# A change to a kernel

A Trainium2 kernel in raw Bass. Each change is traced through the code before it is run; then its result is given, and at the end why.

## The inputs

The reference program's inputs, by name, type and shape:

~~~text
L0_attn_a_x: float32 [4, 512, 128]
L0_attn_a_W: float32 [400, 128]
L0_attn_b_Wi: float32 [128, 128]
L0_attn_b_Wf: float32 [128, 128]
L0_attn_b_Wg: float32 [128, 128]
L0_attn_b_conv_i: float32 [128, 4]
L0_attn_b_conv_f: float32 [128, 4]
L0_attn_b_g_norm_weight: float32 [128]
L0_attn_b_Wo: float32 [128, 128]
L0_ffn_gate_w: float32 [8, 128]
L0_ffn_expert_bias: float32 [8]
L0_ffn_w1: float32 [8, 128, 352]
L0_ffn_w2: float32 [8, 352, 128]
L0_ffn_w3: float32 [8, 128, 352]
~~~

## The kernel

This version passes the check below. Parts that the changes do not touch are left out, as marked.

~~~python
from contextlib import ExitStack
import concourse.bass as bass
from concourse import mybir
F32 = mybir.dt.float32
BF16 = mybir.dt.bfloat16
I32 = mybir.dt.int32
U32 = mybir.dt.uint32
ALU = mybir.AluOpType
ACT = mybir.ActivationFunctionType
AX = mybir.AxisListType
ADD, SUB, MUL = ALU.add, ALU.subtract, ALU.mult
P = 128
B, T, C = 4, 512, 128
NT = B * T // P
# ... lines 15 to 17 left out
GH = 4
NG = H // GH
GROUPS = B * NG
NE, HID = 8, 352
# ... lines 22 to 43 left out
def block_at(r, i, j):
    if i == j:
        return PLAN.index(("diag", r)), P * j
    if j == 1:
        return PLAN.index(("mid", r - r % 2)), 256 * (r % 2) + P * (i - 2)
    u = PLAN.index(("far", r))
    return (u, P * (i - 1)) if j == 0 else (u, 384)
def build(nc, x, W, Wi, Wf, Wg, conv_i, conv_f, gnw, Wo, gate_w, ebias, w1, w2, w3, out):
# ... lines 52 to 55 left out
    gates_d = nc.dram_tensor("gates", [B, 2, 3, H, T], BF16, kind="Internal").ap()
    yr_d = [nc.dram_tensor(f"token_out{m}", [(HT * TOPK + JOBS) * P, C], F32, kind="Internal").ap() for m in range(4)]
    with ExitStack() as ctx:
# ... lines 59 to 83 left out
        xt = sb("xt", [P, NT, C])
# ... lines 85 to 94 left out
        s_x = [sem(f"s_x{b}") for b in range(B)]
# ... lines 96 to 109 left out
        def link(ins, who="dve"):
            count[who] += 1
            engine, done = own[who]
            ins.then_inc(done, 1)
            engine.wait_ge(done, count[who])
# ... lines 115 to 117 left out
        def norm_number(n, b):
            return b if n == 0 else B + NORMS.index((n, b))
# ... lines 120 to 201 left out
        first = sb("first", [P, NE])
# ... lines 203 to 219 left out
        room = sb("room", [P, (2 * B + B) * T])
        qk = room[:, 0:2 * B * T].rearrange("p (n b t) -> p n b t", n=2, b=B)
        gk = room[0:3 * H, 2 * B * T:3 * B * T].bitcast(BF16).rearrange("r (b n t) -> r b n t", b=B, n=2)
# ... lines 223 to 235 left out
        def key_rows_pool(odd):
            g = nc.gpsimd
            if not odd:
                g.wait_ge(s_std, B)
# ... lines 240 to 244 left out
            g.wait_ge(s_vzp, B)
# ... lines 246 to 260 left out
        mx = asb("mx", [P, B, 2])
        mxa = asb("mxa", [P, B, 2])
        most = asb("most", [4, 3])
        mostd = asb("mostd", [4, 3, 4])
        fs = asb("fs", [P, B])
        feps = asb("feps", [P, B])
# ... lines 267 to 270 left out
        Gt = asb("Gt", [P, B, TB, H])
        Ct = asb("Ct", [P, B, TB, H])
        dec = asb("dec", [P, B, NOFF, H])
        rowf = asb("rowf", [P, B, TB, H])
# ... lines 275 to 306 left out
        s_part = sem("s_part")
# ... lines 308 to 328 left out
        s_xa = sem("s_xa")
        BK_S, BK_D, BK_OFF, BK_DIA, BK_T = 0, 4, 5, 6, 7
        GATE_UNITS = ((0,), (1, 2, 3))
        BOUND_UNITS = ((0,), (1,), (2, 3))
# ... lines 333 to 342 left out
        PARTS = 8
        STORES = 16 * 8
        def proj_sync():
            sp = nc.sync
            for b in range(B):
# ... lines 348 to 389 left out
        def rows_of_sync(b, slot, which, first, n, done):
            sp = nc.sync
            src = parts_d[b % 2, which, first:first + n]
            at = first % 8
            for k in range(3):
                to = (QS, KS)[which][24 * k:24 * k + 24, slot, at:at + n, :]
                pieces = src[:, 0:3] if which == 0 else src[:, k:k + 3]
                sp.dma_start(to, pieces.rearrange("h k d t -> (k d) h t")).then_inc(done, 16)
        def first_stack_sync():
            sp = nc.sync
            sp.wait_ge(s_part, 1)
            store_piece_sync(0, 1, 0)
            store_piece_sync(0, 1, 3)
            sp.wait_ge(s_part, 3)
            store_piece_sync(0, 1, 1)
            store_piece_sync(0, 1, 4)
            sp.wait_ge(s_part, 4)
            store_piece_sync(0, 1, 2)
            sp.wait_ge(s_part, 5)
# ... lines 409 to 412 left out
            sp.wait_ge(s_part, 7)
            store_piece_sync(0, 0, 1)
            sp.wait_ge(s_part, PARTS)
# ... lines 416 to 425 left out
        def stack_sync(n):
            sp, b, half, slot = nc.sync, n // 2, n % 2, n % 2
            if half == 0:
                sp.wait_ge(s_part, PARTS * (b + 1))
# ... lines 430 to 448 left out
        def const_pool():
# ... lines 450 to 469 left out
            for b in range(1, B):
# ... lines 471 to 611 left out
                v.wait_ge(s_gTp, 1)
            left = az[:, t].rearrange("p (b i) h -> p b i h", b=nb)
            parts = G3[:, 0:nb]
            link(v.tensor_copy(parts[:, :, :, 0, :], Gt[:, bs]))
            link(v.tensor_tensor(left, Gt[:, bs], parts[:, :, :, 0, :], SUB))
            link(v.tensor_copy(parts[:, :, :, 1, :], left))
            v.tensor_tensor(parts[:, :, :, 2, :], left, parts[:, :, :, 1, :], SUB).then_inc(s_g3, 1)
        def gate_differences_vector(u):
            v = nc.vector
            bs, nb = unit_batches(u), len(GATE_UNITS[u])
            n = 0
            for i in range(1, TB):
                v.tensor_tensor(dec[:, bs, n:n + i, :], bc(Ct[:, bs, i:i + 1, :], [P, nb, i, H]), Gt[:, bs, 0:i, :], SUB)
                n += i
            v.tensor_tensor(rowf[:, bs, 1:TB, :], Gt[:, bs, 1:TB, :], Ct[:, bs, 1:TB, :], SUB).then_inc(s_dif, 1)
        def gate_rows_vector(b):
            v = nc.vector
            v.wait_ge(s_gTp, b + 1)
            v.tensor_copy(gk[:, b, 0, :], ps[0:3 * H, 7, :]).then_inc(s_gT, 1)
            v.wait_ge(s_gT, b + 1)
            v.tensor_scalar(gk[:, b, 1, :], gk[:, b, 0, :], -1.0, None, MUL).then_inc(s_gpart, 1)
        def bound_vector(b, at):
            v = nc.vector
            n = (1, 0)[at]
            v.wait_ge(s_qk, 2 * b + at + 1)
            v.tensor_reduce(mx[:, b, n:n + 1], qk[:, n, b, :], AX.X, ALU.max, apply_absolute_value=True).then_inc(s_mx, 1)
        def bound_most_vector(u):
            v = nc.vector
            n = 2 * len(BOUND_UNITS[u])
            v.wait_ge(s_mxt, u + 1)
            link(v.tensor_reduce(most[0:n, u:u + 1], ps[0:n, BK_M, 0:P], AX.X, ALU.max))
            v.tensor_scalar(mostd[0:n, u, 0:n], ident[0:n, 0:n], most[0:n, u:u + 1], None, MUL).then_inc(s_most, 1)
        def bound_scale_vector(u):
            v = nc.vector
            first, last = BOUND_UNITS[u][0], BOUND_UNITS[u][-1] + 1
            n = 2 * (last - first)
            v.wait_ge(s_mxa, u + 1)
            own, both = fs[:, first:last], mxa[:, first:last, :]
            link(v.tensor_scalar(both.rearrange("p b n -> p (b n)"), ps[:, BK_M, P:P + n], 1e-8, None, MUL))
            link(v.tensor_tensor(own, both[:, :, 0], both[:, :, 1], MUL))
            link(v.tensor_scalar(own, own, 1e-20, 1e30, ALU.max, ALU.min))
            link(v.reciprocal(own, own))
            link(v.tensor_scalar(own, own, 1.25, 1.0, MUL, ALU.min))
            v.tensor_scalar(feps[:, first:last], own, LOG_EPS, None, MUL).then_inc(s_fs, 1)
        def first_parts_vector(b, n, steps=range(4)):
            v = nc.vector
            pt = part[:, b]
            done = PARTS * b + (0 if n else 4)
            scale = fs[:, b:b + 1]
            for step in steps:
                if step:
                    v.wait_ge(s_part, done + step)
                if step == 0 and n == 1:
                    ins = v.tensor_copy(pt[:, 1, 0, :], qk[:, 1, b, :])
                elif step == 0:
                    ins = v.tensor_scalar(pt[:, 0, 0, :], qk[:, 0, b, :], scale, None, MUL)
                elif step == 1 and n == 1:
                    ins = v.tensor_tensor(rest[:, 1, :], qk[:, 1, b, :], pt[:, 1, 0, :], SUB)
                elif step == 1:
                    ins = v.scalar_tensor_tensor(rest[:, 0, :], qk[:, 0, b, :], scale, pt[:, 0, 0, :], MUL, SUB)
                elif step == 2:
                    ins = v.tensor_copy(pt[:, n, 1, :], rest[:, n, :])
                else:
                    ins = v.tensor_tensor(pt[:, n, 2, :], rest[:, n, :], pt[:, n, 1, :], SUB)
                ins.then_inc(s_part, 1)
        def parts_vector(b, step):
            v = nc.vector
            pt = part[:, b % 2]
# ... lines 680 to 686 stand in the diff
                    ins = v.tensor_tensor(rest[:, 1, :], qk[:, 1, b, :], pt[:, 1, 0, :], SUB)
                ins.then_inc(s_part, 1)
            else:
                v.wait_ge(s_part, done + 6)
                v.tensor_tensor(pt[:, n, 2, :], rest[:, n, :], pt[:, n, 1, :], SUB).then_inc(s_part, 1)
        def parts_scalar(b, step):
            a = nc.scalar
            n, k = (step - 1) % 2, step // 5
            if step == 1:
                a.wait_ge(s_store, STORES * (b - 1))
                a.wait_ge(s_fs, bound_unit(b) + 1)
                a.wait_ge(s_qk, 2 * b + 2)
            if k:
                a.wait_ge(s_part, PARTS * b + 4)
                a.activation(part[:, b % 2, n, 1, :], rest[:, n, :], ACT.Copy).then_inc(s_part, 1)
            elif n == 0:
                a.activation(part[:, b % 2, 0, 0, :], qk[:, 0, b, :], ACT.Copy, scale=fs[:, b:b + 1]).then_inc(s_part, 1)
            else:
                a.activation(part[:, b % 2, 1, 0, :], qk[:, 1, b, :], ACT.Copy).then_inc(s_part, 1)
        def decayed_pool(b, n):
            g = nc.gpsimd
            if n == 0:
                g.wait_ge(s_exp, 2 * unit_of(b) + 2)
                g.wait_ge(s_vz, b + 1)
                if b >= 2:
                    g.wait_ge(s_pv, 2 * NG * (b - 1))
            j = OFF[n][1]
            g.tensor_tensor(vp[:, b % 2, n, :, :], va[:, TB * b + j, :, :],
                            bc(dec[:, b, n, :].unsqueeze(2), [P, H, VW]), MUL).then_inc(s_vp, 1)
# ... lines 716 to 722 stand in the diff
        def at(U, offset, stage):
            G, n = divmod(U - offset, PAIRS)
            if 0 <= G < GROUPS and n == 0:
# ... lines 726 to 738 stand in the diff
            if U in X_SLOTS:
                bank_t_turns.append(X_SLOTS[U])
        bank_t_turns.append(X_SLOTS[PAIRS * GROUPS])
        def bank_t_released(what):
            pe, kind = nc.tensor, what[0]
            if kind == "head":
                pe.wait_ge(s_E, what[1] + 1)
            elif kind == "turn":
                pe.wait_ge(s_xT, norm_number(*what[1:]) + 1)
            elif kind == "gate":
                pe.wait_ge(s_sg, what[1] + 1)
            elif kind == "means":
                pe.wait_ge(s_ms, what[1] + 1)
            else:
                pe.wait_ge({"logits": s_rd, "ranks": s_rk, "number": s_id}[kind], what[1] + 1)
        def diff_before(hh):
            return max((h for h in range(hh) if diff_banks[h] == diff_banks[hh]), default=-1)
        def scores_tensor(G, p):
            pe = nc.tensor
            b, g = divmod(G, NG)
            n, half = 2 * b + g // 2, g % 2
            slot = n % 2
            U = PAIRS * G + p
            if p == 0 and G == 0:
                pe.wait_ge(s_early, 16 * 7)
            elif p == 0 and (half == 0 or G == 1):
                pe.wait_ge(s_stack[slot], stacked(n))
            if p == 0:
                if G < 2:
                    pe.wait_ge(s_ones, G + 1)
                pe.wait_ge(s_keys[G % 2], 16 * (GH if G % 2 else 1) * (G // 2 + 1))
            if U >= 2:
                pe.wait_ge(s_A, U - 1)
            for u in (2 * p, 2 * p + 1):
                kind, r = PLAN[u]
                bank = ps[:, BK_S + 2 * (U % 2) + u % 2, :]
                def block(col, width, r, j, t0):
                    h = 4 * half + r
                    return pe.matmul(bank[:, col:col + width], KS[:, slot, h, P * j:P * j + P],
                                     QS[:, slot, h, t0:t0 + width], start=True, stop=True)
                if kind == "diag":
                    for j in range(TB):
                        ins = block(P * j, P, r, j, P * j)
                elif kind == "far":
                    block(0, 384, r, 0, P)
                    ins = block(384, P, r, 2, 3 * P)
                else:
                    block(0, 256, r, 1, 2 * P)
                    ins = block(256, 256, r + 1, 1, 2 * P)
            ins.then_inc(s_S, 1)
            for r in heads_of(p):
                hh = GH * G + r
                if hh == 0:
                    pe.wait_ge(s_vz, B)
                turn = bank_t_turns.index(("head", hh)) if diff_banks[hh] == BK_T else -1
                if turn == 0:
                    pe.wait_ge(s_fs, len(BOUND_UNITS))
                elif turn > 0:
                    bank_t_released(bank_t_turns[turn - 1])
                elif diff_before(hh) >= 0:
                    pe.wait_ge(s_E, diff_before(hh) + 1)
                h = 4 * half + r
                dst = ps[:, diff_banks[hh], :]
                for j in range(TB):
                    pe.matmul(dst[:, P * j:P * j + P], gate_keys(G, r)[:, P * j:P * j + P], QS[:, slot, h, P * j:P * j + P],
                              start=(j == 0), stop=False, skip_group_check=True)
                pe.matmul(dst, identb[:, :], negmask[:, :, :].rearrange("p j t -> p (j t)"), start=False, stop=True,
                          skip_group_check=True).then_inc(s_D, 1)
# ... lines 807 to 821 left out
        def diagonal_sums_tensor(G):
            pe = nc.tensor
            b, g = divmod(G, NG)
            pe.wait_ge(s_PD, GH * (G + 1))
            for j in range(TB):
                for r in range(GH):
                    u, col = block_at(r, j, j)
                    ins = pe.matmul(ps[32 * r:32 * r + VW, BK_DIA, P * j:P * j + P], va[:, TB * b + j, GH * g + r, :],
                                    PP[:, G % 2, u, col:col + P], start=(j == 0), stop=False, skip_group_check=True)
            ins.then_inc(s_pv, 1)
        def turn_sums_tensor(G):
            pe = nc.tensor
            pe.wait_ge(s_O, G + 1)
            for k in range(7):
                bank, at = (BK_OFF, P * k) if k < 3 else (BK_DIA, P * (k - 3))
                ins = pe.transpose(ps[:, bank, at:at + P], OT[:, k, :], ident[:, :])
            ins.then_inc(s_OT, 1)
        def heads_tensor():
            pe = nc.tensor
            pe.wait_ge(s_fill, 64)
            pe.wait_ge(s_const, 8)
            for U in range(LAST):
                if U < PAIRS * GROUPS:
                    scores_tensor(*divmod(U, PAIRS))
                at(U, AT_OFF, off_sums_tensor)
                at(U, AT_DIA, diagonal_sums_tensor)
                at(U, AT_TURN, turn_sums_tensor)
                if U == FRONT['totals']:
                    gate_sums_tensor(1)
                if U in FRONT['rows']:
                    gate_turn_tensor(FRONT['rows'][U])
                if U == FRONT['most']:
                    bound_turn_tensor(2)
                if U == FRONT['scale']:
                    bound_spread_tensor(2)
                prepare_heads_tensor(U)
                if U in TAIL:
                    job_tensor(TAIL.index(U))
        def heads_vector():
            v = nc.vector
            for U in range(LAST):
                if U < PAIRS * GROUPS:
                    v.wait_ge(s_S, U + 1)
                    if U >= 3:
                        v.wait_ge(s_Q, U - 2)
                    bank = BK_S + 2 * (U % 2)
                    v.tensor_scalar(A[:, U % 3, :].bitcast(I32), ps[:, bank:bank + 2, :].rearrange("p k t -> p (k t)").bitcast(I32),
                                    0x7fffffff, None, ALU.bitwise_and).then_inc(s_A, 1)
                at(U, AT_TURN, combine_vector)
                b, k = divmod(U, PAIRS * NG)
                if U == FRONT['totals'] - 1:
                    gate_logs_vector(1)
                if U == FRONT['totals']:
                    gate_totals_vector(1)
                if U == FRONT['parts']:
                    gate_parts_vector(1)
                if U in FRONT['rows']:
                    gate_rows_vector(FRONT['rows'][U])
                if U == FRONT['differences']:
                    gate_differences_vector(1)
                if U in FRONT['bounds']:
                    for n in range(2):
                        bound_vector(FRONT['bounds'][U], n)
                if U == FRONT['most']:
                    bound_most_vector(2)
                if U == FRONT['scale']:
                    bound_scale_vector(2)
                if U in FRONT['clear']:
# ... lines 890 to 899 stand in the diff
        def combine_vector(G):
            v = nc.vector
            b, g = divmod(G, NG)
            v.wait_ge(s_OT, G + 1)
            far, near = (ps[:, bank, :].rearrange("p (k r c) -> p k r c", r=GH, c=32)[:, :, :, 0:VW] for bank in (BK_OFF, BK_DIA))
            hs = slice(GH * g, GH * g + GH)
            v.tensor_tensor(tmp[:], far[:, 0:3], bc(rowf[:, b, 1:TB, hs].unsqueeze(3), [P, 3, GH, VW]), MUL).then_inc(s_Y, 1)
            link(v.tensor_copy(YS[:, 0, hs, :], near[:, 0]))
            v.wait_ge(s_Y, 2 * G + 1)
            v.tensor_tensor(YS[:, 1:TB, hs, :], near[:, 1:4], tmp[:], ADD).then_inc(s_Y, 1)
            v.wait_ge(s_Y, 2 * G + 2)
            if g == NG - 1 and b == B - 1:
                for n in range(3):
                    normal_vector(b, n)
        def normal_vector(b, n):
            v = nc.vector
            if n == 0:
                link(v.reciprocal(rn[:, :, :], YS[:, :, :, HS]))
            if n == 1:
                link(v.tensor_tensor(YS[:, :, :, 0:HS], YS[:, :, :, 0:HS], bc(rn[:, :, :].unsqueeze(3), [P, TB, H, HS]), MUL))
            if n == 2:
                xb = xt[:, TB * b:TB * b + TB, :].rearrange("p t (h d) -> p t h d", h=H)
                v.tensor_tensor(xb, xb, YS[:, :, :, 0:HS], ADD).then_inc(s_xa, 1)
                v.wait_ge(s_xa, b + 1)
        def square_scalar(G, p):
            a = nc.scalar
            U = PAIRS * G + p
            a.wait_ge(s_A, U + 1)
            if p == 0 and G % NG == 0:
                a.wait_ge(s_fs, bound_unit(G // NG) + 1)
            if G >= 2 and p == 0:
                a.wait_ge(s_pv, 2 * (G - 1))
            a.activation(PP[:, G % 2, 2 * p:2 * p + 2, :].rearrange("p k t -> p (k t)"), A[:, U % 3, :], ACT.Square,
                         bias=feps[:, G // NG:G // NG + 1]).then_inc(s_Q, 1)
        def gate_scalar(G, r):
            a = nc.scalar
            hh = GH * G + r
            a.wait_ge(s_D, hh + 1)
            if hh >= 4:
                a.wait_ge(s_PD, hh - 3)
            a.activation(E[:, hh % 4, :], ps[:, diff_banks[hh], :], ACT.Exp).then_inc(s_E, 1)
        def take_sums_scalar(G):
            a = nc.scalar
            a.wait_ge(s_pv, 2 * G + 2)
            if G:
                a.wait_ge(s_OT, G)
            a.activation(OT[:, :, :].rearrange("p k t -> p (k t)"), ps[:, BK_OFF:BK_DIA + 1, :].rearrange("p k t -> p (k t)")[:, P:1024],
                         ACT.Copy).then_inc(s_O, 1)
        def heads_scalar():
            a = nc.scalar
            for U in range(LAST):
                prepare_heads_scalar(U, True)
                if U < PAIRS * GROUPS:
                    G, p = divmod(U, PAIRS)
                    for r in heads_of(p):
                        gate_scalar(G, r)
                    square_scalar(G, p)
# ... lines 957 to 964 stand in the diff
                    job_scalar(TAIL.index(U))
        def heads_pool():
            g = nc.gpsimd
            for G in range(GROUPS):
                for r in range(GH):
                    u = PLAN.index(("diag", r))
                    hh = GH * G + r
                    g.wait_ge(s_E, hh + 1)
                    g.wait_ge(s_Q, PAIRS * G + u // 2 + 1)
                    w = PP[:, G % 2, u, :]
                    g.tensor_tensor(w, w, E[:, hh % 4, :], MUL).then_inc(s_PD, 1)
                    prepare_heads_pool(hh)
                    n = GH * (G % NG) + r - GH - 2
                    if 0 <= n < NOFF and G // NG + 1 < B:
                        decayed_pool(G // NG + 1, n)
        att.close()
        turned = sb("turned", [P, 2, 4, P])
        silu = sb("silu", [P, 2, HID])
        hid = sb("hid", [P, 2, HP])
        ysb = sb("ysb", [P, OUTS, C])
        win = sb("win", [P, 3, C])
        wout = sb("wout", [P, C])
        gn = sb("gn", [P, 1])
        gnh = sb("gnh", [P, 1])
        cw = sb("cw", [P, 2, CONV_K])
        yb = sb("yb", [P, 2, TB, TOPK, C])
        th = sb("th", [P, 2, T])
        fg = sb("fg", [P, 2, T])
        si = sb("si", [P, 2, T])
        sg = sb("sg", [P, 2, T])
        ui = sb("ui", [P, 2, T])
        rec = sb("rec", [P, 2, T])
        osq = sb("osq", [P, 2, T])
        og = sb("og", [P, 2, T])
        msq = sb("msq", [P, B, TB])
        rms = sb("rms", [P, B, TB])
        s_ww = sem("s_ww")
        s_lgp = sem("s_lgp")
        s_rd = sem("s_rd")
        s_re = sem("s_re")
        s_M = sem("s_M")
        s_rank = sem("s_rank")
        s_rk = sem("s_rk")
        s_scaled = sem("s_scaled")
        s_xs = sem("s_xs")
        s_in = sem("s_in")
        s_eq = sem("s_eq")
        s_wts = sem("s_wts")
        s_lane = sem("s_lane")
        s_idp = sem("s_idp")
        s_id = sem("s_id")
        s_job = sem("s_job")
        s_row = [sem(f"s_row{k}") for k in range(ROWS)]
        s_tp = sem("s_tp")
        s_t = sem("s_t")
        s_AB = sem("s_AB")
        s_silu = sem("s_silu")
        s_hid = sem("s_hid")
        s_yp = sem("s_yp")
        s_y = sem("s_y")
        s_ret = [sem(f"s_ret{k}") for k in range(OUTS)]
        s_back = [sem("s_back0"), sem("s_back1")]
        s_xm = sem("s_xm")
        s_wh = sem("s_wh")
        s_tap = sem("s_tap")
        s_cf = sem("s_cf")
        s_fg = sem("s_fg")
        s_ci = sem("s_ci")
        s_gnh = sem("s_gnh")
        s_raw = sem("s_raw")
        s_th = sem("s_th")
        s_si = sem("s_si")
        s_sg = sem("s_sg")
        s_u = sem("s_u")
        s_rec = sem("s_rec")
        s_og = sem("s_og")
        s_sq = sem("s_sq")
        s_ho = sem("s_ho")
        s_ms = sem("s_ms")
        s_rt = sem("s_rt")
# ... lines 1045 to 1057 stand in the diff
        def later(first, scale):
            at = {'add x': (0, 1), 'stats x': (1, 2), 'apply x': (2, 3), 'turn x': (3, 4), 'project': (4, 6), 'taps': (4, 6),
                  'conv f': (4, 7), 'tanh': (5, 8), 'conv i': (5, 8), 'gate': (5, 8), 'silu': (6, 9), 'recur': (6, 9),
                  'squares': (7, 10), 'finish': (8, 10), 'means': (8, 10), 'out': (10, 11),
                  'stats y': (10, 12), 'apply y': (11, 13), 'turn y': (12, 14),
                  'logits': 15, 'softmax': 15, 'exp': 15, 'top': 16, 'first': 16, 'second': 17, 'ranks': 18, 'weigh': 17,
                  'scale': scale, 'slots': 18, 'spread': 19, 'lanes': (19, 20), 'number': 20, 'ids': 20, 'experts': 20,
                  'root x': (-2, -1), 'rms': (6, 8), 'root y': (8, 10)}
            return {k: tuple(n + first for n in slots) if type(slots) is tuple else slots + first for k, slots in at.items()}
        IN_LATER = {1: later(3, (17, 18)), 2: later(1, (18, 19))}
        LAST_SLOT = {0: JOBS, 1: 24, 2: JOBS, 3: JOBS}
        ADDS_IN_LAST = (4, 5)
        X_USES = [("turn", 1, 0), ("turn", 1, 1), ("logits", 0), ("ranks", 0), ("number", 0), ("turn", 1, 2), ("turn", 1, 3),
                  ("logits", 1), ("ranks", 1), ("number", 1)]
        for m in (1, 2):
            X_USES += [("turn", 2, 2 * m - 2), ("turn", 2, 2 * m - 1), ("gate", 2 * m - 2), ("gate", 2 * m - 1), ("means", 2 * m - 2), ("means", 2 * m - 1),
                       ("turn", 3, 2 * m - 2), ("turn", 3, 2 * m - 1), ("logits", m + 1), ("ranks", m + 1), ("number", m + 1)]
        def bank_x_tensor(*which):
            if which in bank_t_turns:
                bank_t_released(bank_t_turns[bank_t_turns.index(which) - 1])
            else:
                bank_t_released(X_USES[X_USES.index(which) - 1])
        def turn_x_tensor(n, b):
            bank_x_tensor("turn", n, b)
            turn_tensor(n, b, BK_X)
        def weights_sync():
            sp = nc.sync
            sp.wait_ge(s_part, PARTS * B)
            sp.wait_ge(s_store, STORES * B)
            sp.dma_start(w13[:, :, 0, 0:HID], w1.rearrange("e c h -> c e h")).then_inc(s_ww, 16)
            sp.dma_start(w13[:, :, 1, 0:HID], w3.rearrange("e c h -> c e h")).then_inc(s_ww, 16)
            for k, (h0, hw) in enumerate(HC):
                sp.dma_start(w2s[0:hw, :, k, :], w2[:, h0:h0 + hw, :].rearrange("e p c -> p e c")).then_inc(s_ww, 16)
        def prepare_tensor(m, stage):
            pe = nc.tensor
            n, hf = 1 + 2 * (m // 2), m % 2
            if stage == "logits":
                pe.wait_ge(s_xT, norm_number(n, 2 * hf + 1) + 1)
                bank_x_tensor("logits", m)
                for i in range(HT):
                    ii = HT * hf + i
                    ins = pe.matmul(ps[:, BK_X, NE * i:NE * i + NE], xT[:, P * ii:P * ii + P], gwT[:, :], start=True, stop=True)
                ins.then_inc(s_lgp, 1)
            if stage == "ranks":
                pe.wait_ge(s_M, m + 1)
                bank_x_tensor("ranks", m)
                flat = chosen[:].rearrange("p t e -> p (t e)")
                pe.matmul(ps[:, BK_X, 0:64], trib[:, :], flat, start=True, stop=True)
                pe.matmul(ps[:, BK_X, 64:128], onesb[:, :], flat, start=True, stop=True).then_inc(s_rank, 1)
            if stage == "number":
                bank_x_tensor("number", m)
                pe.wait_ge(s_in, 2 * (m + 1))
                for r in range(TOPK * HT):
                    if r % HT == 0:
                        pe.wait_ge(s_lane, TOPK * m + r // HT + 1)
                    ins = pe.matmul(ps[:, BK_X, 0:2 * JOBS], inlane[:, r, :], injobid[:, r, :, :].rearrange("p n j -> p (n j)"),
                                    start=(r == 0), stop=(r == TOPK * HT - 1))
                ins.then_inc(s_idp, 1)
        def prepare_scalar(m, stage):
            a = nc.scalar
            if stage == "exp":
                a.wait_ge(s_rd, m + 1)
                a.activation(L8[:], L8[:], ACT.Exp).then_inc(s_re, 1)
            if stage == "high":
                a.wait_ge(s_eq, m + 1)
                a.activation(injobid[:, :, 0, :], injob[:], ACT.Copy, scale=idhi[:, 0:1]).then_inc(s_in, 1)
        def scale_scalar(m, part2):
            a = nc.scalar
# ... lines 1126 to 1131 left out
        def prepare_vector(m, stage):
# ... lines 1133 to 1140 left out
            if stage == "softmax":
# ... lines 1142 to 1148 left out
            if stage == "top":
# ... lines 1150 to 1154 left out
            for k in range(TOPK):
                if stage != ("first", "second")[k]:
# ... lines 1157 to 1166 left out
            if stage == "weigh":
                link(v.tensor_tensor(Q16[:], oh[:], both(L8[:]), MUL))
                v.tensor_reduce(wts[:], Q16[:], AX.X, ADD).then_inc(s_wts, 1)
                v.wait_ge(s_wts, m + 1)
            if stage == "slots":
                v.wait_ge(s_rank, m + 1)
                rank = ps[:, BK_X, 0:64].rearrange("p (t e) -> p t e", e=NE)
                tot = ps[:, BK_X, 64:128].rearrange("p (t e) -> p e t", e=NE)
                link(v.tensor_copy(totE[:], tot))
                link(v.tensor_tensor_scan(cumE[:].rearrange("p e t -> p (e t)"), carry1[:].rearrange("p e t -> p (e t)"),
                                          totE[:].rearrange("p e t -> p (e t)"), 0.0, MUL, ADD))
                link(v.tensor_tensor(cmp16[:], bc(cumE[:, :, HT - 1:HT], [P, NE, HT]), bc(io128[:, :].unsqueeze(1), [P, NE, HT]), ALU.is_gt))
                link(v.tensor_reduce(tiles[:, :], cmp16[:], AX.X, ADD))
                link(v.tensor_tensor_scan(ends[:, :], ones[:, 0:NE], tiles[:, :], 0.0, MUL, ADD))
                link(v.tensor_tensor(first[:, :], ends[:, :], tiles[:, :], SUB))
                link(v.tensor_tensor(cumE[:], cumE[:], totE[:], SUB))
                link(v.scalar_tensor_tensor(cumE[:], bc(first[:, :].unsqueeze(2), [P, NE, HT]), float(P), cumE[:], MUL, ADD))
                v.tensor_tensor(base[:], rank, cumE[:].rearrange("p e t -> p t e"), ADD).then_inc(s_rk, 1)
                v.wait_ge(s_rk, m + 1)
            if stage == "spread":
                link(v.tensor_tensor(Q16[:], oh[:], both(base[:]), MUL))
                link(v.tensor_reduce(slotf[:], Q16[:], AX.X, ADD))
                link(v.tensor_copy(sloti[:], slotf[:]))
                link(v.tensor_scalar(jobi[:], sloti[:], 7, None, ALU.logical_shift_right))
                link(v.tensor_copy(jobof[:], jobi[:]))
                link(v.scalar_tensor_tensor(lane[:], jobof[:], -float(P), slotf[:], MUL, ADD))
            if stage == "spread2":
                flat = jobof[:].rearrange("p k t -> p (k t)")
                wide = [P, TOPK * HT, JOBS]
                v.tensor_tensor(injob[:], bc(iojob[:, :].unsqueeze(1), wide), bc(flat.unsqueeze(2), wide), ALU.is_equal).then_inc(s_eq, 1)
                v.wait_ge(s_eq, m + 1)
                v.tensor_tensor(injobid[:, :, 1, :], injob[:], bc(idlo[:].rearrange("p k t -> p (k t)").unsqueeze(2), wide), MUL).then_inc(s_in, 1)
            for k in range(TOPK):
                if stage != f"lanes{k}":
                    continue
                half = [P, HT, P]
                v.tensor_tensor(inlane[:, HT * k:HT * k + HT, :], bc(iolane[:, :].unsqueeze(1), half),
                                bc(lane[:, k, :].unsqueeze(2), half), ALU.is_equal).then_inc(s_lane, 1)
            if stage == "ids":
                v.wait_ge(s_idp, m + 1)
                link(v.tensor_copy(idh[:, :], ps[:, BK_X, 0:JOBS]))
                link(v.tensor_tensor(idf[:, :], ps[:, BK_X, JOBS:2 * JOBS], idh[:, :], ADD))
                link(v.scalar_tensor_tensor(padf[:, :], idf[:, :], 0.0, idpad[:, :], ALU.is_equal, MUL))
                link(v.scalar_tensor_tensor(idf[:, :], idf[:, :], -float(TOPK * HT), padf[:, :], ADD, ADD))
                link(v.tensor_copy(id_out[:, hf, :], idf[:, :]))
                v.tensor_scalar(id_in[:, hf, :], idf[:, :], float(TOPK * HT * P - 1), None, ALU.min).then_inc(s_id, 1)
            if stage == "experts":
                link(v.tensor_tensor(cmpj[:], bc(iojob[:, :].unsqueeze(2), [P, JOBS, NE]), bc(ends[:, :].unsqueeze(1), [P, JOBS, NE]), ALU.is_ge))
                link(v.tensor_reduce(jobf[:, :], cmpj[:], AX.X, ADD))
                link(v.tensor_scalar(jobf[:, :], jobf[:, :], float(NE - 1), None, ALU.min))
                v.tensor_copy(job_expert[:, hf, :], jobf[:, :]).then_inc(s_job, 1)
        VECTOR_STAGES = ("softmax", "top", "first", "second", "weigh", "slots", "spread", "spread2", "lanes0", "lanes1", "ids", "experts")
        def prepare_heads_tensor(U):
            for b in range(3):
                if U == IN_HEADS[f"turn{b}"]:
                    turn_x_tensor(1, b)
            for stage in ("logits", "ranks", "number"):
                if U == IN_HEADS[stage]:
                    prepare_tensor(0, stage)
        def prepare_heads_scalar(U, exp):
            if exp and U == IN_HEADS["exp"]:
                prepare_scalar(0, "exp")
            if exp and U == IN_HEADS["high"] + 1:
                prepare_scalar(0, "high")
            for b in range(3):
                if not exp and U in IN_HEADS[f"apply{b}"]:
                    norm_scalar(b, IN_HEADS[f"apply{b}"].index(U))
            for k in range(2):
# ... lines 1235 to 1241 stand in the diff
                if U == IN_HEADS[f"sums{b}"]:
                    norm_sums(1, b)
                if U == IN_HEADS[f"moments{b}"]:
                    norm_moments(1, b)
            for stage in VECTOR_STAGES:
                if U == IN_HEADS[stage]:
                    prepare_vector(0, stage)
        def prepare_heads_pool(hh):
            if hh in ROOTS_IN_HEADS:
                norm_root(1, ROOTS_IN_HEADS[hh])
            if hh >= FIRST_FETCH:
                gather_pool(hh - FIRST_FETCH)
        def scaled_sync(m):
            sp = nc.sync
            flat = xs_d[m].rearrange("(p i k) c -> p i k c", p=P, i=HT)
            for k in range(2):
                sp.wait_ge(s_scaled, 2 * m + k + 1)
                sp.dma_start(flat[:, TB * k:TB * k + TB], xs[:, TB * k:TB * k + TB]).then_inc(s_xs, 16)
        def gather_pool(J):
            g = nc.gpsimd
            m, s = divmod(J, JOBS)
            if s == 0:
                g.wait_ge(s_id, m + 1)
                g.wait_ge(s_xs, 32 * (m + 1))
            if J == 0:
                g.wait_ge(s_store, STORES * B)
            if J >= ROWS:
                g.wait_ge(s_tp, turns(J - ROWS))
            g.indirect_dma_start(rows[:, J % ROWS, :], None, xs_d[m],
                                 bass.IndirectOffsetOnAxis(ap=id_in[:, m % 2, s:s + 1], axis=0)).then_inc(s_row[J % ROWS], 16)
        def return_pool(J):
            g = nc.gpsimd
            m, s = divmod(J, JOBS)
            g.wait_ge(s_y, J + 1)
            g.indirect_dma_start(yr_d[m], bass.IndirectOffsetOnAxis(ap=id_out[:, m % 2, s:s + 1], axis=0),
                                 ysb[:, J % OUTS, :], None).then_inc(s_ret[J % OUTS], 16)
        def back_sync(layer, b):
            sp = nc.sync
            m, q = 2 * layer + b // 2, 4 * layer + b
            if b % 2 == 0:
                for k in range(OUTS):
                    sp.wait_ge(s_ret[k], 16 * len(range(k, JOBS * (m + 1), OUTS)))
            if q >= 2:
                sp.wait_ge(s_xm, q - 1)
            src = yr_d[m][0:HT * TOPK * P, :].rearrange("(p i k) c -> p i k c", p=P, i=HT)
            sp.dma_start(yb[:, b % 2], src[:, TB * (b % 2):TB * (b % 2) + TB]).then_inc(s_back[b % 2], 16)
        def add_vector(layer, b):
            v = nc.vector
            v.wait_ge(s_back[b % 2], 16 * (2 * layer + b // 2 + 1))
            y = yb[:, b % 2]
            link(v.tensor_tensor(y[:, :, 0, :], y[:, :, 0, :], y[:, :, 1, :], ADD))
            v.tensor_tensor(xt[:, batch(b), :], xt[:, batch(b), :], y[:, :, 0, :], ADD).then_inc(s_xm, 1)
        def steps(m, t):
            return (JOBS + 3) * m + t + 3
        def turns(J):
            m, s = divmod(J, JOBS)
            return steps(m, s - 2)
        def turn_tensor_step(m, t):
            pe = nc.tensor
            n = steps(m, t)
            if n >= 2:
                pe.wait_ge(s_t, n - 1)
            if 0 <= t - 1 < JOBS:
                J = JOBS * m + t - 1
                pe.wait_ge(s_hid, J + 1)
                for c in range(len(HC)):
                    ins = pe.transpose(ps[:, BK_R, P * c:P * c + P], hid[:, J % 2, P * c:P * c + P], ident[:, :])
            if t + 2 < JOBS:
# ... lines 1310 to 1323 left out
        experts = {}
        def load_expert(J):
            m, s = divmod(J, JOBS)
            experts[J] = nc.tensor.value_load(job_expert[0:1, m % 2, s:s + 1], min_val=0, max_val=NE - 1)
        def up_tensor(J):
# ... lines 1329 to 1333 left out
            e = experts[J]
# ... lines 1335 to 1343 left out
        def down_tensor(J):
# ... lines 1345 to 1347 left out
            e = experts[J]
# ... lines 1349 to 1378 left out
        def between_tensor(m, s):
            if m == 0:
                if s == IN_FIRST["turn"]:
                    turn_x_tensor(1, 3)
                at = IN_FIRST
            elif m < 3:
                at = IN_LATER[m]
                for k in range(2):
                    b = 2 * m - 2 + k
                    if s == at["turn x"][k]:
                        turn_x_tensor(2, b)
                for k in range(2):
# ... lines 1391 to 1395 left out
                    if s == at["turn y"][k]:
# ... lines 1397 to 1399 left out
            for stage in ("logits", "ranks", "number"):
# ... lines 1401 to 1431 left out
        def between_scalar(m, s):
            if m == 0:
                at = IN_FIRST
                if s == at["turn"]:
                    turn_scalar(1, 3, BK_X)
            elif m < 3:
                at = IN_LATER[m]
                for k in range(2):
# ... lines 1440 to 1444 left out
                    if s == at["turn x"][k]:
                        turn_scalar(2, b, BK_X)
                for k in range(2):
# ... lines 1448 to 1452 left out
                    if s == at["turn y"][k]:
# ... lines 1454 to 1456 left out
            if s == at["exp"]:
                prepare_scalar(m + 1, "exp")
            if s == at["spread"]:
                prepare_scalar(m + 1, "high")
# ... lines 1461 to 1482 left out
        def between_vector(m, s):
# ... lines 1484 to 1526 left out
            for stage in VECTOR_STAGES:
                place = at["spread"] if stage == "spread2" else at["lanes"][int(stage[-1])] if stage[:-1] == "lanes" else at[stage]
# ... lines 1529 to 1569 left out
        def conv_vector(b, k):
            v = nc.vector
            bank, to, done = ((BK_F, fg, s_cf), (BK_I, ui, s_ci))[k]
# ... lines 1573 to 1578 left out
            ins.then_inc(done, 1)
# ... lines 1580 to 1671 left out
        def _(sp):
# ... lines 1673 to 1675 left out
            for n in range(1, 2 * B):
                if n == 2 * B - 1:
# ... lines 1678 to 1688 left out
            for b in range(B):
                back_sync(1, b)
                if b % 2:
                    for b2 in (b - 1, b):
                        sp.wait_ge(s_xm, B + b2 + 1)
                        sp.dma_start(out_rows[:, batch(b2), :], xt[:, batch(b2), :]).then_inc(s_out, 16)
            sp.wait_ge(s_out, 16 * B)
# ... lines 1696 to 1781 left out
def kernel(**inputs):
# ... lines 1783 to 1792 left out
    args.append(nc.dram_tensor("out_0_dram", (B, T, C), F32, kind="ExternalOutput").ap())
# ... lines 1794 to 1796 left out
~~~

## The check

Each version is built for the chip and then run in the instruction-level simulator with its race detector on. The run must end, and the outputs must be finite and agree with the reference within bounds. A version can fail by a data race, a semaphore race, a deadlock, NaN or inf, wrong values, a read of memory that it has not written, or a refusal by the build. The simulator fills memory that was never written with NaN and refuses most reads of bytes that still belong to an earlier tile.

## Change 1, to the kernel above

~~~diff
--- before.py
+++ after.py
@@ -680,7 +680,7 @@
             done = PARTS * b
             n = (step - 1) % 2
             if step in (3, 4):
-                v.wait_ge(s_part, done + 2)
+                v.wait_ge(s_part, done + (1, 3)[step - 3])
                 if n == 0:
                     ins = v.scalar_tensor_tensor(rest[:, 0, :], qk[:, 0, b, :], fs[:, b:b + 1], pt[:, 0, 0, :], MUL, SUB)
                 else:
@@ -716,7 +716,9 @@
         AT_OFF, AT_DIA = PAIRS + 3, PAIRS + 4
         AT_TAKE, AT_TURN = PAIRS + 3, 2 * PAIRS + 1
         LAST = PAIRS * (GROUPS + 1) + 4
-        AT_NORMAL = (8, 9, 10)
+        AT_NORMAL = {7: (0, 1), 8: (2,)}
+        PARTS_SCALAR = {1: 1, 2: 2, 8: 5, 9: 6}
+        PARTS_VECTOR = {4: 3, 5: 4, 12: 7, 13: 8}
         FRONT = {'totals': 1, 'parts': 2, 'rows': {3: 1, 4: 2, 5: 3}, 'differences': 6, 'clear': {1: 5, 3: 6},
                  'bounds': {5: 2, 6: 3}, 'most': 7, 'scale': 8}
         T_STARTS = 10
@@ -726,13 +728,13 @@
                 stage(G)
         def heads_of(p):
             return [PLAN[u][1] for u in (2 * p, 2 * p + 1) if PLAN[u][0] == "diag"]
-        X_SLOTS = {37: ("turn", 1, 0), 57: ("turn", 1, 1), 58: ("logits", 0), 64: ("ranks", 0), 69: ("number", 0), 80: ("turn", 1, 2)}
-        X_HELD = (37, 38, 57, 58, 59, 60, 64, 65, 66, 69, 70, 71)
+        X_SLOTS = {44: ("turn", 1, 0), 54: ("turn", 1, 1), 56: ("logits", 0), 63: ("ranks", 0), 69: ("number", 0), 80: ("turn", 1, 2)}
+        X_HELD = (55, 56, 57, 58, 62, 63, 64, 65, 68, 69, 70, 71, 72)
         diff_banks, bank_t_turns = [], []
         for U in range(PAIRS * GROUPS):
             for r in heads_of(U % PAIRS):
                 hh = len(diff_banks)
-                other = U >= T_STARTS and U not in X_HELD and (hh == 0 or diff_banks[-1] == BK_D)
+                other = U >= T_STARTS and U not in X_HELD and diff_banks[-1] == BK_D
                 diff_banks.append(BK_T if other else BK_D)
                 if other:
                     bank_t_turns.append(("head", hh))
@@ -890,10 +892,11 @@
                     if U == 1:
                         v.wait_ge(s_vz, B)
                     v.memset(ps[:, FRONT['clear'][U], :], 0.0).then_inc(s_zb, 1)
-                if 0 < b < B - 1 and k in (3, 4, 7, 8):
-                    parts_vector(b + 1, k)
-                if b and k in AT_NORMAL:
-                    normal_vector(b - 1, AT_NORMAL.index(k))
+                if 0 < b < B - 1 and k in PARTS_VECTOR:
+                    parts_vector(b + 1, PARTS_VECTOR[k])
+                if 0 < b < B and k in AT_NORMAL:
+                    for n in AT_NORMAL[k]:
+                        normal_vector(b - 1, n)
                 prepare_heads_vector(U)
                 if U in TAIL:
                     job_vector(TAIL.index(U))
@@ -957,8 +960,8 @@
                 b, k = divmod(U, PAIRS * NG)
                 if U == FRONT['differences'] + 1:
                     decays_scalar(1)
-                if 0 < b < B - 1 and k in (1, 2, 5, 6):
-                    parts_scalar(b + 1, k)
+                if 0 < b < B - 1 and k in PARTS_SCALAR:
+                    parts_scalar(b + 1, PARTS_SCALAR[k])
                 at(U, AT_TAKE, take_sums_scalar)
                 prepare_heads_scalar(U, False)
                 if U in TAIL:
@@ -1045,13 +1048,13 @@
         s_xr = sem("s_xr")
         BK_A, BK_B, BK_R, BK_Y, BK_F, BK_I, BK_X = 0, 1, 3, 4, 5, 6, 7
         TAIL = [81, 83, 85, 87]
-        IN_HEADS = {'sums0': 31, 'moments0': 32, 'apply0': (34, 35), 'turn0': 37, 'sums1': 51, 'moments1': 52, 'apply1': (54, 55),
-                    'turn1': 57, 'logits': 58,
-                    'softmax': 59, 'exp': 60, 'top': 61, 'first': 62, 'second': 63, 'ranks': 64, 'weigh': 64, 'scale0': 65,
-                    'scale1': 66, 'slots': 65, 'spread': 66, 'spread2': 67, 'high': 67, 'lanes0': 67, 'lanes1': 68, 'number': 69,
-                    'ids': 70, 'experts': 71, 'sums2': 71, 'moments2': 73, 'apply2': (77, 78), 'turn2': 80}
+        IN_HEADS = {'sums0': 31, 'moments0': 32, 'apply0': (34, 39), 'turn0': 44, 'sums1': 48, 'moments1': 49, 'apply1': (50, 51),
+                    'turn1': 54, 'logits': 56, 'softmax': 57, 'exp': 58, 'top': 59, 'first': 60, 'second': 61, 'ranks': 63, 'weigh': 61,
+                    'scale0': 62,
+                    'scale1': 63, 'slots': 63, 'spread': 64, 'spread2': 65, 'high': 65, 'lanes0': 66, 'lanes1': 67, 'number': 69,
+                    'ids': 71, 'experts': 72, 'sums2': 70, 'moments2': 73, 'apply2': (77, 78), 'turn2': 80}
         FIRST_FETCH = 58
-        ROOTS_IN_HEADS = {26: 0, 42: 1, 59: 2}
+        ROOTS_IN_HEADS = {26: 0, 39: 1, 59: 2}
         IN_FIRST = {'stats': 4, 'apply': 5, 'turn': 6, 'logits': 7, 'softmax': 8, 'exp': 8, 'top': 9, 'first': 10, 'second': 11,
                     'ranks': 12, 'weigh': 12, 'scale': (12, 13), 'slots': 13, 'spread': 14, 'lanes': (15, 16), 'number': 17,
                     'ids': 17, 'experts': 18, 'taps': 19}
@@ -1235,7 +1238,7 @@
                 if exp and U == IN_HEADS[f"scale{k}"]:
                     scale_scalar(0, k)
             for b in range(3):
-                if not exp and U + 1 == IN_HEADS[f"turn{b}"]:
+                if not exp and U + (2 if b < 2 else 1) == IN_HEADS[f"turn{b}"]:
                     turn_scalar(1, b, BK_X)
         def prepare_heads_vector(U):
             for b in range(3):
~~~

### Trace

1. The hunks in order.
- `parts_vector`: the wait of steps 3 and 4 goes from `done + 2` to `done + 1` and `done + 3` (`s_part`, `rest`, `part`).
- `AT_NORMAL` becomes a dict, and `PARTS_SCALAR`, `PARTS_VECTOR` are new: slot tables only.
- `X_SLOTS`, `X_HELD`, `other`: the order in which bank 7 (`BK_T`, `BK_X`) passes between heads and other work.
- `heads_vector`: uses the tables; normals only for `0 < b < B`.
- `heads_scalar`: uses `PARTS_SCALAR`.
- `IN_HEADS`, `ROOTS_IN_HEADS`: new slots; root 1 moves to pool head 39.
- `prepare_heads_scalar`: `turn_scalar` for b = 0, 1 goes two units before the tensor turn.

2. Sizes. `h = 4 * half + r` with `n = 2 * b + g // 2` and `n // 2 == b` gives NG = 4 and 16 groups. `X_SLOTS[PAIRS * GROUPS]` with key 80 gives PAIRS = 5. PLAN is left out; `block_at` shows four diag, four far and two mid entries, ten in all. The natural layout has one diag in each pair p = 0..3 and none in p = 4. The old hold at 37, 38 fits that layout but does not prove it.

3. `parts_vector`. Does step 3 read `pt[:, 0, 0, :]` too early? Scalar step 1 writes it and increments `s_part`; step 2 follows on the same queue. ScalarE and VectorE are strict FIFO queues, as the Trainium skill's PSUM page says. Value `done + 1` therefore includes step 1, provided all earlier increments have landed. For b = 3, step 8 of b = 2 is on VectorE at U = 33; scalar step 1 is at U = 41, after `a.wait_ge(s_A, U + 1)` has reached 42, which a VectorE instruction later than step 8 posts. The base is 24, so 25 needs step 1. For b = 2 the earlier sixteen come from `first_parts_vector`, whose calls are left out.

4. Step 4 reads `pt[:, 1, 0, :]` from scalar step 2. From `done`, value `done + 3` needs steps 1, 2 and 3: step 5 is behind `a.wait_ge(s_part, PARTS * b + 4)`, so no other increment can stand in. Step 2 and step 3 increments are unordered, but the wait needs both, in either order. The same shape stands in `pe.wait_ge(s_in, 2 * (m + 1))`, fed by ScalarE "high" and VectorE "spread2". What closes it is the count, since no smaller subset of the possible increments reaches 3.

5. Does step 3 overwrite `rest[:, 0, :]` while it is read? Its former readers are, for b = 3, scalar step 5 and vector step 7 of the earlier batch, and for b = 2 steps 2 and 3 of `first_parts_vector`, all counted below `done`. Closed by step 3 above.

6. Part slots for b = 1: scalar 21, 22, 28, 29; vector 24, 25, 32, 33. Vector 24 needs scalar 21; vector 25 needs 22; scalar 28 needs vector 25; vector 32 needs scalar 29 through `done + 6`. All look backwards. `stack_sync` waits for 24 at vector U = 33, and scores of that stack start at U = 40. No cycle.

7. Normals. Is `YS` complete at k = 7? For batch 0, G = 3 combines at U = 15 + 11 = 26; normals run at 27, 27, 28, and G = 4 combines at 31. Batch 1: 46, then 47, 47, 48; next combine at 51. Each normal ends in a link or in `v.wait_ge(s_xa, b + 1)`, so two in one unit are ordered. `sums1` at 48 runs in `prepare_heads_vector`, after normal 2 in the same unit. For b = 4, k = 7 at U = 87 would repeat batch 3 after `combine_vector(15)` at 86; `0 < b < B` stops that.

8. Bank 7 and the earlier scalar turn. ScalarE now stops in `turn_scalar` at U = 42 until the tensor turn at 44. Can the tensor reach it? A bank 7 head at U = 43 would need ScalarE's gate of U = 43, which is behind the stalled turn, and 43 is not in `X_HELD`. With the layout of step 2, hh = 8 at U = 10 takes bank 7 and heads alternate: even hh in bank 7, odd in `BK_D`. No hold occurs before 55. U = 42 has hh = 34, in bank 7, whose gate ScalarE runs before the turn. U = 43 has hh = 35, in `BK_D`, whose predecessor is 33. U = 44 has no head. So `bank_t_released` waits for `s_E` 35, already due.

9. Other tensor waits to 44: scores 44 need `s_A` 43, VectorE's unit 42, which needs `s_Q` 40, ScalarE's unit 39. `diagonal_sums_tensor(7)` at 44 needs `s_PD` 32, from gates at U ≤ 38. `take_sums_scalar(7)` at 43 follows the stall, but its `s_pv` comes from the tensor before the turn. It closes. The lines of `off_sums_tensor` are left out.

10. The second turn: ScalarE at 52, tensor at 54. hh = 42 at U = 52 is in bank 7 and gated before; hh = 43 at 53 is in `BK_D`. Scores 54 need `s_A` 53, VectorE unit 52, which needs `s_Q` 50. Diagonal sums 9 need `s_PD` 40; pool head 39 increments `s_PD` before `prepare_heads_pool`, so the root does not block it. Apply 1 at 50, 51 precedes ScalarE's stop.

11. Root 1 at hh = 39 lies at U = 48, while `moments1` is at 49. If the root waits for the moments, the pool waits one unit; its next head is hh = 40 at U = 50, and VectorE's unit 49 asks nothing of the pool later than that. If the moments wait for the root, hh = 39 is reachable from scalar 48. Neither direction closes a cycle on the printed lines.

12. The routing. Logits on tensor 56 wait for `s_xT`; softmax 57, exp 58, top 59, first 60, second and weigh 61 follow. `VECTOR_STAGES` puts weigh after second, and `later` also gives both the same slot, 17. Scale at scalar 62 follows weigh. Ranks on tensor 63 and slots on VectorE 63 share a unit: tensor 63 needs `s_M` from 61 and `s_A` 62, so VectorE may wait there safely.

13. Bank 7 later: holds 55 to 58 cover logits until softmax; hh = 48 at U = 60 is gated before ranks. Holds 62 to 65 cover ranks until slots. hh = 53 at 66 takes the bank; 68 to 72 are held over number (69) and ids (71). hh = 59 at 73 waits for `s_id`. Then 61 at 76 and 63 at 78, all gated before scalar 79's turn for tensor 80. The list is built in issue order, heads before the X slot of a unit.

14. Spread2 at 65 feeds "high" at scalar 66 through `s_eq`; lanes 66, 67 feed number 69. Pool head 58 (U = 72) waits for `s_id` from 71 and `s_xs` after scale 63. `sums2` at 70 follows normals at 67, 68. No wait looks forward.

15. Weighing: no fault shows. The riskiest new access is the two-unit-early `turn_scalar`; the alternation that leaves hh = 35 and 43 in `BK_D` closes it, given the assumed PLAN. Next is the `s_part` wait at `done + 3`, closed by the count. A pass is forecast; what stays open lies in lines left out.

Verdict before the run: it passes the check (chance of passing: 80 in 100).

### Result

The version passed the check. It also gave the right result on a Trainium2 chip.

## Why change 1 passed

A near version failed with a data race:

~~~text
RaceCondition: Single-core race (core 0)
READ(xt) without proper synchronization with prior op WRITE(xt) which is DVE instruction #373, but this READ is only synchronized with DVE instructions through #371.
Prior Instruction I-11155 : DVE TensorTensor out=[dt.float32@xt_set+1536:[[2048, 128], [1, 512]]] in=[dt.float32@xt_set+1536:[[2048, 128], [1, 512]], dt.float32@YS_set:[[576, 128], [9, 64], [1, 8]]] op=AluOpType.add  update:S[s_xa]++1
Current Instruction I-11162 : DVE BNStats wait:S[s_xa]>=4 out=[dt.float32@st6_set+72:[[96, 128], [1, 6]]] in=[dt.float32@xt_set+1536:[[2048, 128], [1, 128]]] 
~~~

From that version to this one:

~~~diff
--- before.py
+++ after.py
@@ -895,5 +895,5 @@
                 if 0 < b < B - 1 and k in PARTS_VECTOR:
                     parts_vector(b + 1, PARTS_VECTOR[k])
-                if b and k in AT_NORMAL:
+                if 0 < b < B and k in AT_NORMAL:
                     for n in AT_NORMAL[k]:
                         normal_vector(b - 1, n)
~~~

The weakest place is the end of the VectorE loop. `LAST = PAIRS * (GROUPS + 1) + 4` is 89 with PAIRS 5 and 16 groups, so U reaches 88 and b becomes 4. `combine_vector(15)` at U = 86 already runs `normal_vector(3, n)` for n = 0, 1, 2, and its add raises `s_xa` to 4. The line `if 0 < b < B and k in AT_NORMAL:` keeps units 87 and 88 out.

With `if b and k in AT_NORMAL`, k = 7 repeats n = 0 and 1 at 87, and k = 8 repeats the add into `xt` at 88. That add would make `s_xa` 5, while its own wait and BNStats' `wait:S[s_xa]>=4` are already met by the first add. The message shows this pair: I-11155 writes `xt_set+1536`, I-11162 reads it, ordered only through #371, not #373. The rule here is the race detector's: a same-engine read after a write on VectorE needs a wait or an explicit drain that covers that write. The repeated add would also spoil the values (not run).

The earlier kernel had `if b`, but its slots (8, 9, 10) let only n = 0 repeat, at U = 88. That merely rewrites `rn` from column HS, which n = 1 leaves alone.

The trace in hindsight. The forecast was right. Step 7 decided it: it placed the repeat of batch 3 at U = 87, after `combine_vector(15)` at 86, and named `0 < b < B` as what stops it. Step 15 ranked the early `turn_scalar` and the `done + 3` wait above that guard, although the near version broke at the guard. Recounted against the code: heads 34, 35, 42 and 43, the bank 7 order to head 63, `s_PD` 32 and 40, and the part slots. The layout of PLAN in step 8 was assumed; the bodies behind `norm_root` (step 11), `s_M` (step 12) and `off_sums_tensor` (step 9) were left out. The pass settles that these waits end in this version, not the assumed layout itself.

To carry over. When a per-unit stage table moves earlier in a loop with a drain tail past the last batch, run the last units by hand and check which stages now repeat there. A repeated read-modify-write is not covered by a reader's wait that the first run's increment already meets.
